# A change to a kernel

A Trainium2 kernel in raw Bass. Each change is traced through the code before it is run; then its result is given, and at the end why.

## The inputs

From the reference program:

~~~python
kernel_name = 'mk_perceiver_d2_seqx_r2_e4c3b0'
~~~

The reference program's inputs, by name, type and shape:

~~~text
x: float32 [1, 512, 512]
ctx_1024: float32 [1, 8192, 512]
mask_BxS2_bk0: bool [1, 8192]
mask_Bx1xSxS2_ik1: int32 [1, 1, 512, 8192]
L0_xattn_Wq: float32 [512, 512]
L0_xattn_bq: float32 [512]
L0_xattn_Wkv: float32 [1024, 512]
L0_xattn_bkv: float32 [1024]
L0_xattn_qn_w: float32 [32]
L0_xattn_qn_b: float32 [32]
L0_xattn_kn_w: float32 [32]
L0_xattn_kn_b: float32 [32]
L0_xattn_Wo: float32 [512, 512]
L0_xattn_bo: float32 [512]
L0_attn_w_qkv: float32 [512, 1536]
L0_attn_b_qkv: float32 [1536]
L0_attn_w_out: float32 [512, 512]
L0_attn_b_out: float32 [512]
L0_ffn_router: float32 [512, 8]
L0_ffn_W1: float32 [8, 512, 2048]
L0_ffn_W2: float32 [8, 2048, 512]
L1_xattn_Wq: float32 [512, 512]
L1_xattn_bq: float32 [512]
L1_xattn_Wk: float32 [512, 512]
L1_xattn_bk: float32 [512]
L1_xattn_Wv: float32 [512, 512]
L1_xattn_bv: float32 [512]
L1_xattn_Wo: float32 [512, 512]
L1_xattn_bo: float32 [512]
L1_attn_cantor_coords: float32 [1024]
L1_attn_Wq: float32 [512, 512]
L1_attn_Wk: float32 [512, 512]
L1_attn_Wv: float32 [512, 512]
L1_attn_Wo: float32 [512, 512]
L1_attn_bo: float32 [512]
L1_ffn_Wg: float32 [512, 8]
L1_ffn_W1: float32 [8, 512, 1024]
L1_ffn_W2: float32 [8, 1024, 512]
~~~

## The kernel

This version passes the check below. Parts that the changes do not touch are left out, as marked.

~~~python
from contextlib import ExitStack
import numpy as np
import concourse.bass as bass
from concourse import mybir
F32 = mybir.dt.float32
BF16 = mybir.dt.bfloat16
I32 = mybir.dt.int32
U8 = mybir.dt.uint8
ALU = mybir.AluOpType
ACT = mybir.ActivationFunctionType
AX = mybir.AxisListType
P = 128
D = 512
T = 512
NQ = T // P
DC = D // P
H = 16
HD = D // H
# ... lines 19 to 21 left out
NB = S2 // KB
KT_ = KB // P
E = 8
NR = 15
# ... lines 26 to 33 left out
C_N0, C_L0, C_N1, C_L1, C_NR, C_E, C_M = 0, 1, 32, 33, 64, 65, 81
def consts():
# ... lines 36 to 42 left out
    c = {"ident": np.eye(P), "group_mean": (p[:, None] // HD == p[None, :] // HD) / HD,
         "before": (p[:, None] < p[None, :]) * 1.0, "upto": (p[:, None] <= p[None, :]) * 1.0,
         "ones": np.ones((P, P)), "ramp": np.tile(p[None, :], (P, 1)) * 1.0,
# ... lines 46 to 66 left out
    for _ in range(3):
# ... lines 68 to 70 left out
class Attention:
    def __init__(self, name, wq, wk, wv, wo, bo, fixed=None, count=None, norm=False, row_mask=False,
                 keys_begun=False, lists=None):
# ... lines 74 to 78 left out
        self.keys_begun = keys_begun
# ... lines 80 to 95 left out
def wait_alone(eng, sem, value):
    eng.wait_ge(sem, value)
    eng.sem_inc(UNWAITED[0], 1)
def raised(nc, m, loops, further={}):
    fresh, m.fresh = m.fresh, []
    if not loops:
        return 0
    for j, sem in enumerate(fresh):
        (nc.gpsimd, nc.sync, nc.vector)[j % 3].sem_inc(sem, 1 + further.get(sem, 0))
    nc.all_engine_barrier()
    return 1
# ... lines 107 to 124 left out
def active_blocks(nc, m, tag, count):
    weights_loaded = m.sem(tag + "_wk")
    steps_done, products_done, loaded = m.sem(tag + "_dve"), m.sem(tag + "_pe"), m.sem(tag + "_loaded")
    F, POS, LST = m.small[0:NB, 80:81], m.small[0:NB, 82:83], m.small[0:NB, 84:84 + NB]
    with nc.Block() as block:
        @block.sync
        def _(sp):
            sp.dma_start(m.CON[:, :, :], m.d["consts"].rearrange("p (k n) -> p k n", n=P)).then_inc(loaded, 16)
            sp.dma_start(m.KMW[0:NB, :], m.d["keymask"]).then_inc(loaded, 16)
            sp.wait_ge(loaded, 32)
            for t, src in ((m.VT[:, :, :], m.d["vectors"].rearrange("p (v c) -> p v c", c=4)),
                           (m.X[:, :, :], m.d["x"].rearrange("(t p) d -> p t d", p=P))):
                sp.dma_start(t, src).then_inc(loaded, 16)
            sp.dma_start(m.WK[:, :, :], m.d["L0x_wk"].rearrange("(c p) n -> p c n", p=P)).then_inc(weights_loaded, 16)
            sp.wait_ge(loaded, 64)
        @block.vector
        def _(dve):
            v = nc.vector
            v.memset(m.CTL[:, :], 0).then_inc(steps_done, 1)
            v.memset(m.MINUS1[:, :], -1.0).then_inc(steps_done, 1)
            dve.wait_ge(loaded, 32)
            v.tensor_copy(m.IDB[:, :], m.ident[:, :]).then_inc(steps_done, 1)
            v.tensor_reduce(F, m.KM[0:NB, 0:KB], AX.X, ALU.max).then_inc(steps_done, 1)
            v.memset(m.ONEB[:, :], 1.0).then_inc(steps_done, 1)
            v.tensor_copy(m.PICK[:, :], m.pick.to_broadcast([P, P])).then_inc(steps_done, 1)
            dve.wait_ge(steps_done, 6)
            v.tensor_scalar(F, F, 0.0, None, ALU.is_gt).then_inc(steps_done, 1)
            dve.wait_ge(products_done, 1)
            v.tensor_copy(POS, m.bank[2][0:NB, 0:1]).then_inc(steps_done, 1)
            dve.wait_ge(steps_done, 8)
            v.tensor_scalar(LST, m.ramp[0:NB, 1:NB + 1], POS, F, ALU.is_equal, ALU.mult).then_inc(steps_done, 1)
            dve.wait_ge(products_done, 2)
            v.tensor_copy(m.CTL[0:1, count:count + 1 + NB], m.bank[3][0:1, 0:1 + NB]).then_inc(steps_done, 1)
            dve.wait_ge(steps_done, 10)
            dve.wait_ge(weights_loaded, 16)
            centre(dve, v, m.WK, m.small[:, 0:DC * H], steps_done, 10)
            dve.wait_ge(steps_done, 13)
        @block.tensor
        def _(pe):
            t = nc.tensor
            pe.wait_ge(loaded, 32)
            pe.wait_ge(steps_done, 7)
            t.matmul(m.bank[2][0:NB, 0:1], m.upto[0:NB, 0:NB], F, start=True, stop=True).then_inc(products_done, 1)
            pe.wait_ge(steps_done, 9)
            t.matmul(m.bank[3][0:1, 0:1], m.ones[0:NB, 0:1], F, start=True, stop=True)
            t.matmul(m.bank[3][0:1, 1:1 + NB], m.index[0:NB, 0:1], LST, start=True, stop=True).then_inc(products_done, 1)
def unmasked_blocks(nc, m, tag, unmasked, count):
    steps_done, products_done = m.sem(tag + "_dve"), m.sem(tag + "_pe")
    F, POS, LST, RF = m.small[0:NB, 80:81], m.small[0:NB, 82:83], m.small[0:NB, 84:84 + NB], m.small[:, 116:120]
# ... lines 174 to 199 left out
        def tensor(pe):
            t = nc.tensor
            pe.wait_ge(steps_done, 4)
            for q in range(NQ):
                t.matmul(m.bank[0][0:NB, 0:1], unmasked[:, q, :], m.ones[:, 0:1], start=q == 0, stop=q == NQ - 1)
            for q in range(NQ):
                t.matmul(m.bank[0][0:NB, 1 + q:2 + q], m.ones[:, 0:NB], RF[:, q:q + 1], start=False, stop=True,
                         skip_group_check=True)
            for q in range(NQ):
                last = t.matmul(m.bank[1][:, q * P:(q + 1) * P], m.RA[:, q:q + 1].to_broadcast([P, P]), m.ident[:, :],
                                start=True, stop=True)
            last.then_inc(products_done, 1)
            pe.wait_ge(steps_done, 9)
            t.matmul(m.bank[2][0:NB, 0:1], m.upto[0:NB, 0:NB], F, start=True, stop=True).then_inc(products_done, 1)
            pe.wait_ge(steps_done, 11)
            t.matmul(m.bank[3][0:1, 0:1], m.ones[0:NB, 0:1], F, start=True, stop=True)
            t.matmul(m.bank[3][0:1, 1:1 + NB], m.index[0:NB, 0:1], LST, start=True, stop=True).then_inc(products_done, 1)
    return Parts
def normalised_rows(nc, m, tag):
    steps_done, std_ready, transposed, copied = m.sem(tag + "_ln"), m.sem(tag + "_ln_sqrt"), m.sem(tag + "_ln_tr"), m.sem(tag + "_ln_xnt")
    ST, MV, SD = m.small[:, 0:24], m.small[:, 24:32], m.small[:, 32:36]
    class Parts:
        ready = copied
        @staticmethod
        def vector(dve):
            v = nc.vector
            for t in range(NQ):
                v.bn_stats(ST[:, 6 * t:6 * t + 6], m.X[:, t, :]).then_inc(steps_done, 1)
            dve.wait_ge(steps_done, 4)
            for t in range(NQ):
                v.bn_aggr(MV[:, 2 * t:2 * t + 2], ST[:, 6 * t:6 * t + 6]).then_inc(steps_done, 1)
            dve.wait_ge(steps_done, 8)
            v.tensor_scalar(SD, MV.rearrange("p (t k) -> p t k", k=2)[:, :, 1], 1e-5, None, ALU.add).then_inc(steps_done, 1)
            dve.wait_ge(std_ready, 1)
            v.reciprocal(SD, SD).then_inc(steps_done, 1)
            dve.wait_ge(steps_done, 10)
            for t in range(NQ):
                v.tensor_scalar(m.XN[:, t, :], m.X[:, t, :], MV[:, 2 * t:2 * t + 1], SD[:, t:t + 1],
                                ALU.subtract, ALU.mult).then_inc(steps_done, 1)
        @staticmethod
        def vector_copies(dve):
            v = nc.vector
            for c in (0, 2):
                dve.wait_ge(transposed, c + 1)
                v.tensor_copy(m.XNT[:, c, :], m.bank[c][:, :]).then_inc(copied, 1)
        @staticmethod
        def root(act):
            act.wait_ge(steps_done, 9)
            nc.scalar.activation(SD, SD, ACT.Sqrt).then_inc(std_ready, 1)
        @staticmethod
        def copies(act):
            for c in (1, 3):
                act.wait_ge(transposed, c + 1)
                nc.scalar.activation(m.XNT[:, c, :], m.bank[c][:, :], ACT.Copy).then_inc(copied, 1)
        @staticmethod
        def tensor(pe):
            pe.wait_ge(steps_done, 14)
            for c in range(DC):
                for t in range(NQ):
# ... lines 259 to 264 stand in the diff
    dve.wait_ge(steps_done, k + 1)
    v.tensor_scalar(MW, MW, 1.0 / HD, None, ALU.mult).then_inc(steps_done, 1)
    dve.wait_ge(steps_done, k + 2)
    v.tensor_tensor(Wg, Wg, MW.unsqueeze(2).to_broadcast([P, DC * H, HD]), ALU.subtract).then_inc(steps_done, 1)
    return k + 3
def rows(g, n=HD):
    return slice(HD * g, HD * g + n)
# ... lines 272 to 278 stand in the diff
    wq_loaded, wv_loaded = (m.sem(f"{n}_w{x}") for x in "qv")
    steps_done, centred = m.sem(n + "_dve"), m.sem(n + "_centred")
# ... lines 281 to 297 left out
    KSRC, VSRC = (m.CT, m.CTV) if dyn else (m.XNT, m.XNT)
# ... lines 299 to 312 left out
    begun = L.keys_begun
    B = raised(nc, m, dyn, {context_loaded: 16, k_projected: DC, k_read: DC, keys_final: DC} if begun else {})
# ... lines 315 to 325 left out
    with nc.Block() as block:
        @block.sync
        def _(sp):
            nb = blocks_to_do(sp, m, L)
            def load_context(j, t, sem):
                sp.dma_start(t[:, :, :], m.d["ctx"][block_of(sp, j)].rearrange("a p c k -> (a p) c k")).then_inc(sem, 16)
# ... lines 332 to 398 left out
        def _(pe):
# ... lines 400 to 513 left out
                last.then_inc(biases_read, 1)
            if not begun:
# ... lines 516 to 527 stand in the diff
                def query_variances(first):
                    pe.wait_ge(q_read, first + 2)
# ... lines 530 to 562 left out
        def _(act):
# ... lines 564 to 597 left out
            def squared_query(c):
# ... lines 599 to 601 left out
                a.activation(QF[:, c, :], m.bank[c % 2], ACT.Identity, bias=b).then_inc(q_read, 1)
            def query_roots(first):
                act.wait_ge(q_variance, first // 2 + 1)
                s = slice(HD * first, HD * (first + 2))
                a.activation(m.RSTDQ[s, :], m.bank[6 + first // 2][s, :], ACT.Sqrt, bias=m.EPS[s, :]).then_inc(q_root, 1)
# ... lines 607 to 610 left out
            if not dyn:
                act.wait_ge(steps_done, 2)
                for c in range(DC):
                    keys(0, c)
                    scaled_query(c)
# ... lines 616 to 622 stand in the diff
                for c in range(DC):
# ... lines 624 to 630 stand in the diff
                query_roots(0)
                squared_query(2)
# ... lines 633 to 684 left out
        def _(pool):
# ... lines 686 to 710 left out
        def _(dve):
# ... lines 712 to 766 left out
            if norm:
                v.memset(m.EPS[:, :], 1e-6).then_inc(steps_done, 1)
                for b in ("qn_w", "qn_b"):
                    v.tensor_scalar(m.vec(b), m.vec(b), SCALE, None, ALU.mult).then_inc(steps_done, 1)
                dve.wait_ge(biases_read, 1)
                for j, b in enumerate((L.bq, L.bk)):
                    v.tensor_tensor(m.vec(b), m.vec(b), m.bank[5][:, 4 * j:4 * j + 4], ALU.subtract).then_inc(steps_done, 1)
            elif not dyn:
                v.tensor_scalar(m.vec(L.bq), m.vec(L.bq), SCALE, None, ALU.mult).then_inc(steps_done, 1)
            else:
                v.tensor_scalar(m.RAROWS[:, :], m.RAROW[:, :], SCALE, None, ALU.mult).then_inc(steps_done, 1)
            if not dyn:
                dve.wait_ge(steps_done, 2)
                if U:
# ... lines 781 to 791 stand in the diff
                def invert_query(first):
                    dve.wait_ge(q_root, first + 2 + first // 2 + 1)
                    s = m.RSTDQ[HD * first:HD * (first + 2), :]
                    v.reciprocal(s, s).then_inc(q_inverse, 1)
                def scale_query(c):
                    dve.wait_ge(q_spread, c + 1)
                    v.tensor_tensor(QF[:, c, :], QF[:, c, :], m.bank[2 + c], ALU.mult).then_inc(q_scaled, 1)
                for half in range(2):
                    dve.wait_ge(scores_ready, B + half + 1)
                    s = m.KW[:, 2 * half:2 * half + 2, :]
                    v.tensor_tensor(s, s, m.pair[1 + half], ALU.mult).then_inc(scores_taken, 1)
# ... lines 803 to 821 left out
def shifts(nc, m, L):
    n = L.name
    steps_done, transposed, cleared, shifts_written = (m.sem(n + x) for x in ("_shift_dve", "_shift_tr", "_shift_zero", "_shift_copied"))
    R, PART = m.small[:, 0:64], m.MXB
    parts = m.NMX.rearrange("p (a w) -> p a w", w=HD)
    class Parts:
        flags = steps_done
        flags_at = 11
        ready = shifts_written
# ... lines 831 to 836 left out
        def vector(dve):
# ... lines 838 to 848 left out
            if L.row_mask:
                F = m.small[0:1, 64:64 + NB]
# ... lines 851 to 858 left out
        def scalar(act):
            for c in (1, 3):
                act.wait_ge(transposed, c + 1 + L.row_mask)
                nc.scalar.activation(m.SHIFT[:, c, :], m.bank[c], ACT.Copy).then_inc(shifts_written, 1)
        @staticmethod
        def tensor(pe):
            if L.row_mask:
                nc.tensor.matmul(m.bank[4][0:1, 0:NQ * NB], m.ones[:, 0:1], m.SUMS[:, :, :], start=True, stop=True).then_inc(transposed, 1)
            pe.wait_ge(steps_done, 10)
            for c in range(DC):
                for q in range(NQ):
                    at = (q * DC + c) * P
                    last = nc.tensor.transpose(m.bank[c][:, q * P:(q + 1) * P], m.NMX[:, at:at + P], m.ident[:, :])
                last.then_inc(transposed, 1)
    return Parts
def project_out(nc, m, L, router_loaded):
# ... lines 875 to 885 stand in the diff
            sp.dma_start(WO[:, :, :], m.d[L.wo].rearrange("(c p) n -> p c n", p=P)).then_inc(m.wo_loaded, 16)
            sp.dma_start(m.RAROWS[:, :], m.d["bo"][L.bo]).then_inc(m.wo_loaded, 16)
        @staticmethod
        def tensor(pe, sum_taken, sums, added_up, additions):
# ... lines 890 to 897 left out
            for half in HALVES:
                pe.wait_ge(inverted, 1 + (half is HALVES[1]))
                for c in range(DC):
                    for g in range(G):
                        last = t.matmul(m.bank[SPREAD[c]][rows(g), half], m.chunk_rows[rows(g), rows(c)], INV[rows(g), half],
                                        start=True, stop=True)
# ... lines 904 to 918 stand in the diff
                last.then_inc(logits_done, 1)
            pe.wait_ge(m.wo_loaded, 32)
            if router_loaded is not None:
# ... lines 922 to 926 left out
            for q in range(NQ):
# ... lines 928 to 931 left out
                last.then_inc(output_ready, 1)
# ... lines 933 to 941 stand in the diff
            pool.wait_ge(m.wo_loaded, 32)
            for q in range(NQ):
                nc.gpsimd.tensor_tensor(m.X[:, q, :], m.X[:, q, :], m.RAROWS[:, :], ALU.add).then_inc(x_added, 1)
        @staticmethod
        def scalar(act):
            a = nc.scalar
            a.activation(m.WARM[:, :], m.ones[0:1, 0:1], ACT.Sqrt)
# ... lines 949 to 965 stand in the diff
            dve.wait_ge(denominators, 1)
            for half in HALVES:
                v.reciprocal(INV[:, half], m.bank[0][:, half]).then_inc(inverted, 1)
            for c in range(DC):
                dve.wait_ge(spread, DC + c + 1)
                v.tensor_tensor(m.OACC[:, c, :], m.OACC[:, c, :], m.bank[SPREAD[c]], ALU.mult).then_inc(normalised, 1)
            dve.wait_ge(x_added, NQ)
            for q in range(NQ):
# ... lines 974 to 990 stand in the diff
def weighted_values(nc, m, L, weights):
    M = shifts(nc, m, L)
    slots_cleared, next_loaded = m.sem(L.name + "_slots"), m.sem(L.name + "_next")
# ... lines 994 to 998 left out
    steps = [(c, k) for c in range(DC) for k in range(KT_)]
    NS = len(steps)
    dyn = L.fixed is None
# ... lines 1002 to 1004 left out
    B = raised(nc, m, dyn, {product_done: NP - 1, sum_taken: NP - 1, added_up: 1})
# ... lines 1006 to 1009 left out
    with nc.Block() as block:
        @block.sync
        def _(sp):
            nb = blocks_to_do(sp, m, L)
            def load_mask(j):
                b = sp.value_load(m.CTL[0:1, (bass.ds(j + (L.count + 1), 1) if not isinstance(j, int) else slice(j + L.count + 1, j + L.count + 2))],
                                  min_val=0, max_val=NB - 1)
# ... lines 1017 to 1049 left out
        def _(pe):
# ... lines 1051 to 1128 left out
        def _(pool):
            M.gpsimd(pool)
            O.gpsimd(pool)
        @block.scalar
        def _(act):
            nb = blocks_to_do(act, m, L)
            a = nc.scalar
            def exponentials(i, s):
                c, k = steps[s]
                q0, q1 = L.queries_of[kt[k]]
                act.wait_ge(product_done, tile_free(i, s))
                act.wait_ge(sum_taken, tile_free(i, s))
                for half in range(2):
                    act.wait_ge(scores_ready, (i * NS + s) * 2 + half + 1 + B)
                    a.activation(m.PE_[:, s % NP, 2 * half:2 * half + 2, q0:q1], m.pair[(2 * s + half) % 3][:, :, q0:q1],
                                 ACT.Exp).then_inc(exp_ready, 1)
            def body(i):
                a.activation(m.WARM[:, :], m.MINUS1[0:1, :], ACT.Exp)
                for s in range(NS):
                    exponentials(i, s)
            M.scalar(act)
            over_blocks(act, L, nb, body)
            O.scalar(act)
        @block.vector
        def _(dve):
# ... lines 1154 to 1164 left out
            def body(i):
# ... lines 1166 to 1172 left out
                for s, (c, k) in enumerate(steps):
# ... lines 1174 to 1182 left out
                    else:
                        v.tensor_tensor(dst, dst, m.PE_[:, s % NP, :, q0:q1], ALU.add).then_inc(sum_taken, 1)
# ... lines 1185 to 1194 left out
            over_blocks(dve, L, nb, body)
            O.vector(dve)
# ... lines 1197 to 1215 stand in the diff
    ONE = [s[:, 32:64], s[:, 64:96]]
    T1, T2 = s[:, 96:128], s[:, 128:160]
    MM = [s[:, 160:164], s[:, 164:168]]
    IX, AA, BB = s[:, 168:172], s[:, 172:176], s[:, 176:180]
    SM = s[:, 180:212]
# ... lines 1221 to 1226 stand in the diff
        return x.unsqueeze(2).to_broadcast([P, NQ, E])
    ramp8 = m.ramp[:, 0:E].unsqueeze(1).to_broadcast([P, NQ, E])
    GW = m.GW[:, :].rearrange("p (t k) -> p t k", k=2)
    GS = m.GS[:, :].rearrange("p (t k) -> p t k", k=2)
# ... lines 1231 to 1233 left out
    XE = m.KF[:, :, :].rearrange("p c n -> p (c n)")[:, 0:DC * RS].rearrange("p (c n) -> p c n", n=RS)
    EX = m.V[:, :, :].rearrange("p c n -> p (c n)")[:, 0:8 * RS].rearrange("p (a b n) -> p a b n", a=2, b=2)
    HS = m.PB[:, :, :, :].rearrange("p a b n -> p (a b n)")[:, 0:4 * NF * RS].rearrange("p (a n) -> p a n", n=RS)
# ... lines 1237 to 1242 stand in the diff
    slots = (NR + 1) * RS
    XS, YS = (t[0:slots, :].rearrange("(r s) d -> r s d", s=RS) for t in (m.XS, m.YS))
    with nc.Block() as block:
        @block.vector
        def _(dve):
            v = nc.vector
            m.steps = 0
            def do(ins):
                m.steps += 1
                ins.then_inc(steps_done, 1)
                dve.wait_ge(steps_done, m.steps)
# ... lines 1254 to 1277 left out
            dve.wait_ge(products_done, 1)
# ... lines 1279 to 1284 left out
            def one_hot(e):
                for q in range(NQ):
                    do(v.tensor_scalar(HOT[:, e, q, :], m.wide_ramp[:, 0:RS], RK[:, E * q + e:E * q + e + 1],
                                       SM[:, E * q + e:E * q + e + 1], ALU.is_equal, ALU.mult))
            one_hot(0)
            m.mark["hot"] = m.steps
# ... lines 1291 to 1296 stand in the diff
            one_hot(1)
            m.mark["hot1"] = m.steps
            do(v.tensor_scalar(T2, RK, float(RS), None, ALU.is_ge))
# ... lines 1300 to 1312 left out
            dve.wait_ge(products_done, 3)
# ... lines 1314 to 1321 left out
            else:
                dve.wait_ge(exp_ready, 1)
                do(v.tensor_scalar(BB, AA, 1.0, None, ALU.add))
# ... lines 1325 to 1330 stand in the diff
                    for k in range(NF):
                        out = HS[:, 4 * k:4 * k + 4, :].rearrange("p (a b) n -> p a (b n)", a=2)
                        ex = EX[:, k % 2]
                        if relu2:
# ... lines 1335 to 1337 left out
                            v.tensor_tensor(out, ex, ex, ALU.mult).then_inc(hidden_copied, 1)
# ... lines 1339 to 1346 stand in the diff
                        dve.wait_ge(extra_stored, i * 16 + B)
# ... lines 1348 to 1361 stand in the diff
                sp.dma_start(W1[k], m.d[w1][e, k].rearrange("a p c n -> (a p) c n")).then_inc(w1_loaded[k], 16)
            def load_w2(e, k):
                sp.dma_start(W2[k], m.d[w2][e, k].rearrange("a p c n -> (a p) c n")).then_inc(w2_loaded[k], 16)
            for k in range(NF):
                load_w1(slice(0, 1), k)
            for k in range(NF):
# ... lines 1368 to 1374 stand in the diff
            nr = sp.value_load(m.CTL[0:1, C_NR:C_NR + 1], min_val=0, max_val=NR)
            with sp.Fori(0, NR) as i:
                with sp.If(i < nr):
                    with sp.If(i + 1 < nr):
# ... lines 1379 to 1381 left out
                            load_w1(e, k)
# ... lines 1383 to 1388 stand in the diff
            for q in range(NQ):
                for k in range(2):
                    j = 2 * q + k
# ... lines 1392 to 1398 stand in the diff
            for q in range(NQ):
                for k in range(2):
                    j = 2 * q + k
                    nc.gpsimd.indirect_dma_start(GY[:, j, :], None, m.YS[:, :],
                                                 bass.IndirectOffsetOnAxis(ap=m.GSI[:, j:j + 1], axis=0)).then_inc(gathered[j], 16)
            pool.wait_ge(gathered[2 * NQ - 1], 16)
        @block.scalar
        def _(act):
            act.wait_ge(steps_done, m.mark["exp"])
# ... lines 1408 to 1411 left out
            act.wait_ge(steps_done, m.mark["counted"])
            nr = act.value_load(m.CTL[0:1, C_NR:C_NR + 1], min_val=0, max_val=NR)
            with act.Fori(0, NR) as i:
                with act.If(i < nr):
# ... lines 1416 to 1420 left out
                    with act.If(i + 1 < nr):
                        at = nc.s_assert_within(i, 0, NR - 2, skip_runtime_bounds_check_because="inside If(i + 1 < nr)")
                        act.wait_ge(scattered, 2 * NQ * 16)
                        wait_alone(act, transposed, i + 2 + B)
# ... lines 1425 to 1445 stand in the diff
            pe.wait_ge(steps_done, m.mark["selected"])
            for q in range(NQ):
                last = t.matmul(m.bank[6][0:E, 0:1], r3(SM)[:, q, :], m.ones[:, 0:1], start=q == 0, stop=q == NQ - 1)
            t.matmul(m.bank[7][:, 0:NQ * E], m.before[:, :], SM, start=True, stop=False, skip_group_check=True)
            for b in range(NQ - 1):
                last = t.matmul(m.bank[7][:, E * (b + 1):NQ * E].rearrange("p (t e) -> p t e", e=E), m.ones[:, :],
                                r3(SM)[:, b:b + 1, :].to_broadcast([P, NQ - 1 - b, E]), start=False, stop=b == NQ - 2,
                                skip_group_check=True)
            last.then_inc(products_done, 1)
# ... lines 1455 to 1461 stand in the diff
                    for q in range(NQ):
                        last = t.matmul(out, m.XN[:, q, d * P:(d + 1) * P], HOT[:, e, q, :], start=q == 0, stop=q == NQ - 1)
                last.then_inc(transposed, 1)
            pe.wait_ge(steps_done, m.mark["hot"])
            hot_rows(0)
            pe.wait_ge(steps_done, m.mark["of_round"])
            t.matmul(m.bank[6][0:1, 0:16], m.ones[0:E, 0:1], LE, start=True, stop=True).then_inc(products_done, 1)
            def transposes(i):
                pe.wait_ge(rows_loaded, (i - 1) * (32 if XTRA else 16) + B)
                for d in range(DC):
                    out = tokens[:, d // 2, (d % 2) * RS:(d % 2) * RS + RS]
                    last = t.transpose(out[:, 0:P], ROWS[:, d * P:(d + 1) * P], m.ident[:, :])
                    if XTRA:
                        last = t.transpose(out[:, P:RS], ROWSX[:, d * P:(d + 1) * P], m.ident[0:XTRA, 0:XTRA])
                last.then_inc(transposed, 1)
            pe.wait_ge(steps_done, m.mark["counted"])
            nr = pe.value_load(m.CTL[0:1, C_NR:C_NR + 1], min_val=0, max_val=NR)
            with pe.Fori(0, NR) as i:
                with pe.If(i < nr):
                    pe.wait_ge(tokens_copied, i + 1 + B)
                    for k in range(NF):
                        pe.wait_ge(w1_loaded[k], i * 16 + 16 + B)
                        pe.wait_ge(hidden_copied, i * NF + max(0, k - 1) + B)
                        for f in range(4):
                            out = hidden[k % 2][:, f // 2, (f % 2) * RS:(f % 2) * RS + RS]
                            for d in range(DC):
                                last = t.matmul(out, W1[k][:, d, f * P:(f + 1) * P], XE[:, d, :], start=d == 0, stop=d == DC - 1)
                        last.then_inc(hidden_ready[k], 1)
                    with pe.If(i < 1):
# ... lines 1491 to 1497 stand in the diff
                    for k in range(NF):
# ... lines 1499 to 1512 left out
                        t.matmul(YXB[0:XTRA, :], m.fold[:, 0:XTRA], YX4, start=True, stop=True).then_inc(extra_summed, 1)
# ... lines 1514 to 1522 stand in the diff
        m.d = d
        m.mark = {}
        def sb(name, shape, dt=F32):
            return ctx.enter_context(nc.sbuf_tensor(name, shape, dt))
        m.open_sems, m.fresh = [], []
        def sem(name):
            m.open_sems.append(nc.alloc_semaphore(name=name))
            m.fresh.append(m.open_sems[-1])
            return m.open_sems[-1]
# ... lines 1532 to 1535 left out
        m.sem = sem
        m.X, m.XN, m.XNT = sb("X", [P, NQ, D]), sb("XN", [P, NQ, D]), sb("XNT", [P, DC, T])
        m.BIG = sb("BIG", [P, 8 * DC * KB])
        m.KF, m.CT, m.V = sb("KF", [P, DC, KB]), sb("CT", [P, DC, KB]), sb("V", [P, KT_, D])
        m.PB, m.PS = sb("PB", [P, 2, G, T]), sb("PS", [P, G, T])
        m.ACC = sb("ACC", [P, 2, DC, T])
        m.OACC, m.DACC = m.ACC[:, 0], m.ACC[:, 1]
# ... lines 1543 to 1554 left out
        m.WQ, m.WK, m.WV = (sb(x, [P, DC, D]) for x in ("WQ", "WK", "WV"))
        m.MASK = sb("MASK", [P, 2, NQ, KB])
# ... lines 1557 to 1569 left out
        m.GS, m.GW, m.GSI = sb("GS", [P, 2 * NQ]), sb("GW", [P, 2 * NQ]), sb("GSI", [P, 2 * NQ], I32)
# ... lines 1571 to 1573 left out
        m.small, m.CTL = sb("small", [P, 264]), sb("CTL", [1, C_M + NB + 1], I32)
        tiles = {k: m.CON[:, i, :] for i, k in enumerate(CONST)}
        m.ident, m.gmean, m.before, m.upto, m.ones, m.ramp, m.rows, m.chunk_cols, m.head_cols, m.head_rows, m.chunk_rows = (
            tiles[k] for k in CONST)
# ... lines 1578 to 1582 left out
        banks = ctx.enter_context(nc.psum_tensor("banks", [P, 8, 512], F32))
        m.bank = [banks[:, i, :] for i in range(8)]
# ... lines 1585 to 1587 left out
        m.XS, m.YS = (nc.dram_tensor(x, ((NR + 1) * (P + HD), D), F32, kind="Internal").ap() for x in ("x_slots", "y_slots"))
# ... lines 1589 to 1598 left out
        layer_done()
        attention(nc, m, L1x, ((m.WK, "L1a_wk"), (m.WQ, "L1a_wq")))
# ... lines 1601 to 1613 stand in the diff
    d = {"x": a["x"][0]}
    d["ctx"] = a["ctx_1024"][0].reshape(NB, KB, DC, P).transpose(0, 3, 2, 1)
# ... lines 1616 to 1656 left out
~~~

## The check

Each version is built for the chip and then run in the instruction-level simulator with its race detector on. The run must end, and the outputs must be finite and agree with the reference within bounds. A version can fail by a data race, a semaphore race, a deadlock, NaN or inf, wrong values, a read of memory that it has not written, or a refusal by the build. The simulator fills memory that was never written with NaN and refuses most reads of bytes that still belong to an earlier tile. The race detector takes semaphore waits and drains, with what follows from them, as order. Queue order serves between TensorE's matmuls and transposes, except in the row-tile case below; on another engine it does not order a compute instruction's write after an earlier compute instruction's read, whatever the distance. It also counts as data races, when nothing orders them, two engines on one PSUM bank and 32-partition quadrant, reads included; two matmuls from different row tiles of one tiling mode into one bank and quadrant; and two Pool instructions in which different Q7 cores both read or both write the same 16 partitions, the cores being counted from each operand's start partition. A wait on an engine's compute instruction covers its earlier compute instructions. Most reads of SBUF or PSUM bytes last written under another tensor's name are refused, padding included.

## Change 1, to the kernel above

~~~diff
--- before.py
+++ after.py
@@ -259,6 +259,43 @@
                     last = nc.tensor.transpose(m.bank[c][:, t * P:(t + 1) * P], m.XN[:, t, c * P:(c + 1) * P], m.ident[:, :])
                 last.then_inc(transposed, 1)
     return Parts
+def normalised_tiles(nc, m, n, turned):
+    steps_done, std_ready, transposed, copied = (m.sem(n + x) for x in ("_ln", "_ln_sqrt", "_ln_tr", "_ln_xnt"))
+    ST, MV, SD = m.small[:, 0:24], m.small[:, 24:32], m.small[:, 32:36]
+    STEPS = 5
+    class Parts:
+        ready = copied
+        @staticmethod
+        def vector(dve, q):
+            v = nc.vector
+            v.bn_stats(ST[:, 6 * q:6 * q + 6], m.X[:, q, :]).then_inc(steps_done, 1)
+            dve.wait_ge(steps_done, STEPS * q + 1)
+            v.bn_aggr(MV[:, 2 * q:2 * q + 2], ST[:, 6 * q:6 * q + 6]).then_inc(steps_done, 1)
+            dve.wait_ge(steps_done, STEPS * q + 2)
+            v.tensor_scalar(SD[:, q:q + 1], MV[:, 2 * q + 1:2 * q + 2], 1e-5, None, ALU.add).then_inc(steps_done, 1)
+            dve.wait_ge(std_ready, q + 1)
+            v.reciprocal(SD[:, q:q + 1], SD[:, q:q + 1]).then_inc(steps_done, 1)
+            dve.wait_ge(steps_done, STEPS * q + 4)
+            v.tensor_scalar(m.XN[:, q, :], m.X[:, q, :], MV[:, 2 * q:2 * q + 1], SD[:, q:q + 1],
+                            ALU.subtract, ALU.mult).then_inc(steps_done, 1)
+            if q == NQ - 1:
+                dve.wait_ge(steps_done, STEPS * NQ)
+        @staticmethod
+        def root(act, q):
+            act.wait_ge(steps_done, STEPS * q + 3)
+            nc.scalar.activation(SD[:, q:q + 1], SD[:, q:q + 1], ACT.Sqrt).then_inc(std_ready, 1)
+        @staticmethod
+        def copy(act, q):
+            act.wait_ge(transposed, q + 1)
+            nc.scalar.activation(m.XNT[:, :, q * P:(q + 1) * P], m.bank[turned[q]].rearrange("p (c n) -> p c n", n=P),
+                                 ACT.Copy).then_inc(copied, 1)
+        @staticmethod
+        def turn(pe, q):
+            pe.wait_ge(steps_done, STEPS * q + STEPS)
+            for c in range(DC):
+                last = nc.tensor.transpose(m.bank[turned[q]][:, c * P:(c + 1) * P], m.XN[:, q, c * P:(c + 1) * P], m.ident[:, :])
+            last.then_inc(transposed, 1)
+    return Parts
 def centre(dve, v, W, MW, steps_done, k):
     Wg = W[:, :, :].rearrange("p c (h f) -> p (c h) f", f=HD)
     v.tensor_reduce(MW, Wg, AX.X, ALU.add).then_inc(steps_done, 1)
@@ -272,7 +309,7 @@
 def row_maxima(nc, m, L):
     n = L.name + "_max"
     dyn, norm = L.fixed is None, L.norm
-    N = normalised_rows(nc, m, n) if dyn else None
+    N = normalised_rows(nc, m, n) if dyn and not L.keys_begun else None
     U = unmasked_blocks(nc, m, n + "_blocks", m.UNMASKED[:, :, :], L.lists) if L.lists is not None else None
     whole = dyn and not L.row_mask
     counting = norm
@@ -516,12 +553,13 @@
                 all_keys(0, range(DC))
             if norm:
                 variances(0)
-            N.tensor(pe)
             if not begun:
+                N.tensor(pe)
                 pe.wait_ge(wq_loaded, 16)
             if norm:
                 pe.wait_ge(centred, 3)
-            pe.wait_ge(N.ready, DC)
+            if not begun:
+                pe.wait_ge(N.ready, DC)
             all_queries(0)
             all_queries(1)
             if norm:
@@ -616,7 +654,8 @@
                 for kb in range(KT_):
                     values(0, kb)
                 return
-            N.root(act)
+            if not begun:
+                N.root(act)
             if norm:
                 act.wait_ge(steps_done, 6)
             if not begun:
@@ -624,7 +663,8 @@
                     keys(0, c)
             if norm:
                 key_roots(0)
-            N.copies(act)
+            if not begun:
+                N.copies(act)
             if norm:
                 squared_query(0)
                 squared_query(1)
@@ -781,11 +821,13 @@
                     U.vector(dve)
                 maxima(0, False)
                 return
-            N.vector(dve)
+            if not begun:
+                N.vector(dve)
             if norm:
                 dve.wait_ge(wq_loaded, 16)
                 centre(dve, v, m.WQ, m.small[:, 96:96 + DC * H], centred, 0)
-            N.vector_copies(dve)
+            if not begun:
+                N.vector_copies(dve)
             if norm:
                 for part in range(4):
                     invert(0, part)
@@ -875,11 +917,10 @@
     n = L.name + "_out"
     denominators, inverted, spread = (m.sem(n + x) for x in ("_den", "_inv", "_spread"))
     normalised, chunk_ready, output_ready, x_added = (m.sem(n + x) for x in ("_norm", "_biased", "_proj", "_x"))
-    steps_done, std_ready, transposed, copied = (m.sem(n + x) for x in ("_ln", "_ln_sqrt", "_ln_tr", "_ln_xnt"))
     m.wo_loaded, logits_done = m.sem(n + "_wo"), m.sem(n + "_logits")
-    ST, MV, SD = m.small[:, 0:24], m.small[:, 24:32], m.small[:, 32:36]
-    INV, SPREAD, OUT, TURNED = m.DACC[:, 0, :], (1, 2, 3, 4), (5, 6, 7, 0), (1, 2, 3, 4)
-    WO, STEPS, HALVES = m.WV, 5, (slice(0, T // 2), slice(T // 2, T))
+    INV, SPREAD, OUT = m.DACC[:, 0, :], (1, 2, 3, 4), (5, 6, 7, 0)
+    WO, HALVES = m.WV, (slice(0, T // 2), slice(T // 2, T))
+    N = normalised_tiles(nc, m, n, SPREAD)
     class Parts:
         @staticmethod
         def load_output_weights(sp):
@@ -904,15 +945,10 @@
                     last.then_inc(spread, 1)
             def project(q, c):
                 return t.matmul(m.bank[OUT[q]], m.OACC[:, c, q * P:(q + 1) * P], WO[:, c, :], start=c == 0, stop=c == DC - 1)
-            def turn(q):
-                pe.wait_ge(steps_done, STEPS * q + STEPS)
-                for c in range(DC):
-                    last = t.transpose(m.bank[TURNED[q]][:, c * P:(c + 1) * P], m.XN[:, q, c * P:(c + 1) * P], m.ident[:, :])
-                last.then_inc(transposed, 1)
             def logits(q):
                 if router_loaded is None:
                     return
-                pe.wait_ge(copied, q + 1)
+                pe.wait_ge(N.ready, q + 1)
                 for d in range(DC):
                     last = t.matmul(m.bank[OUT[0]][:, E * q:E * q + E], m.XNT[:, d, q * P:(q + 1) * P], m.WR[:, d, :],
                                     start=d == 0, stop=d == DC - 1)
@@ -933,9 +969,9 @@
                 if q > 1:
                     logits(q - 2)
                 if q:
-                    turn(q - 1)
+                    N.turn(pe, q - 1)
             logits(NQ - 2)
-            turn(NQ - 1)
+            N.turn(pe, NQ - 1)
             logits(NQ - 1)
         @staticmethod
         def gpsimd(pool):
@@ -949,17 +985,12 @@
             for c in range(DC):
                 act.wait_ge(normalised, c + 1)
                 a.activation(m.OACC[:, c, :], m.OACC[:, c, :], ACT.Identity, bias=m.vec(L.bv)[:, c:c + 1]).then_inc(chunk_ready, 1)
-            def copy(q):
-                act.wait_ge(transposed, q + 1)
-                a.activation(m.XNT[:, :, q * P:(q + 1) * P], m.bank[TURNED[q]].rearrange("p (c n) -> p c n", n=P),
-                             ACT.Copy).then_inc(copied, 1)
             for q in range(NQ):
-                act.wait_ge(steps_done, STEPS * q + 3)
-                a.activation(SD[:, q:q + 1], SD[:, q:q + 1], ACT.Sqrt).then_inc(std_ready, 1)
+                N.root(act, q)
                 if q:
-                    copy(q - 1)
-            copy(NQ - 1)
-            act.wait_ge(copied, NQ)
+                    N.copy(act, q - 1)
+            N.copy(act, NQ - 1)
+            act.wait_ge(N.ready, NQ)
         @staticmethod
         def vector(dve):
             v = nc.vector
@@ -974,17 +1005,7 @@
                 dve.wait_ge(output_ready, q + 1)
                 v.tensor_tensor(m.X[:, q, :], m.X[:, q, :], m.bank[OUT[q]], ALU.add).then_inc(x_added, 1)
                 dve.wait_ge(x_added, NQ + q + 1)
-                v.bn_stats(ST[:, 6 * q:6 * q + 6], m.X[:, q, :]).then_inc(steps_done, 1)
-                dve.wait_ge(steps_done, STEPS * q + 1)
-                v.bn_aggr(MV[:, 2 * q:2 * q + 2], ST[:, 6 * q:6 * q + 6]).then_inc(steps_done, 1)
-                dve.wait_ge(steps_done, STEPS * q + 2)
-                v.tensor_scalar(SD[:, q:q + 1], MV[:, 2 * q + 1:2 * q + 2], 1e-5, None, ALU.add).then_inc(steps_done, 1)
-                dve.wait_ge(std_ready, q + 1)
-                v.reciprocal(SD[:, q:q + 1], SD[:, q:q + 1]).then_inc(steps_done, 1)
-                dve.wait_ge(steps_done, STEPS * q + 4)
-                v.tensor_scalar(m.XN[:, q, :], m.X[:, q, :], MV[:, 2 * q:2 * q + 1], SD[:, q:q + 1],
-                                ALU.subtract, ALU.mult).then_inc(steps_done, 1)
-            dve.wait_ge(steps_done, STEPS * NQ)
+                N.vector(dve, q)
             if router_loaded is not None:
                 dve.wait_ge(logits_done, NQ)
     return Parts
@@ -1197,19 +1218,23 @@
 def attention(nc, m, L, weights):
     row_maxima(nc, m, L)
     weighted_values(nc, m, L, weights)
-def mixture(nc, m, tag, w1, w2, F, RS, probs, relu2, following=None):
+def mixture(nc, m, tag, w1, w2, F, RS, probs, relu2, following=None, result=None):
     NF = F // KB
     XTRA = RS - P
     steps_done, products_done, exp_ready = (m.sem(tag + x) for x in ("_rt_dve", "_rt_pe", "_rt_act"))
     scattered, gathered = m.sem(tag + "_scattered"), [m.sem(f"{tag}_gathered{j}") for j in range(2 * NQ)]
     next_loaded, next_keys, next_copied = (m.sem(f"{tag}_next{x}") for x in ("_loaded", "_keys", "_copied"))
+    N = normalised_tiles(nc, m, tag + "_next", (2, 3, 4, 5)) if following else None
+    shares_turned, shares_copied, last_ready, out_stored = (m.sem(tag + x) for x in ("_share_tr", "_share_in", "_last", "_out"))
     m.fresh = []
     w1_loaded, w2_loaded, hidden_ready, w2_used = ([m.sem(f"{tag}_{x}_{k}") for k in range(NF)] for x in ("w1", "w2", "h", "used"))
     rows_loaded, transposed, tokens_copied = (m.sem(tag + x) for x in ("_rows", "_tr", "_tokens"))
     activated, hidden_copied, extra_ready, extra_copied = (m.sem(tag + x) for x in ("_sigmoid", "_act", "_extra", "_extra_in"))
     extra_summed, output_copied, extra_output_copied = (m.sem(tag + x) for x in ("_folded", "_yout", "_yextra"))
     output_stored, extra_stored = m.sem(tag + "_ystored"), m.sem(tag + "_xstored")
-    B = raised(nc, m, True)
+    unstored = 16 if result is not None else 0
+    B = raised(nc, m, True, {output_stored: unstored})
+    BO = B + unstored
     x_added = m.sem(tag + "_xadd")
     s = m.small
     LG = s[:, 0:32]
@@ -1221,6 +1246,7 @@
     NE, RD, CU = s[0:E, 212:213], s[0:E, 213:214], s[0:E, 214:215]
     LE = s[0:E, 216:232]
     RK = s[:, 232:264]
+    REL, LB = T1[:, 8:16], T1[:, 16:17]
     def r3(x):
         return x.rearrange("p (t e) -> p t e", e=E)
     def bc(x):
@@ -1237,6 +1263,8 @@
     Y, YX4, YX = m.PS[:, 0, :], m.PS[:, 1, :], m.PS[0:XTRA, 2, :]
     GY = m.ACC[:, :, :, :].rearrange("p a c n -> p (a c) n")
     HOT = m.ACC[:, :, :, :].rearrange("p a c n -> p (a c n)")[:, 0:2 * NQ * RS].rearrange("p (e q n) -> p e q n", e=2, q=NQ)
+    SHARE, SHARE1, SHARES = m.PS[:, 2, :], m.PS[:, 3, 0:P], m.PS[:, 1, :]
+    KSRC, NEXT = m.MASK[:, 0], (0, 1, 6, 7)
     hidden = [m.pair[j][:, :, 0:2 * RS] for j in range(2)]
     tokens = m.pair[2][:, :, 0:2 * RS]
     YB, YXB = m.bank[6], m.bank[7]
@@ -1291,6 +1319,7 @@
             dve.wait_ge(products_done, 2)
             do(v.tensor_scalar(m.CTL[0:1, C_NR:C_NR + 1], m.bank[3][0:1, 16:17], float(E), None, ALU.add))
             m.mark["counted"] = m.steps
+            do(v.tensor_copy(LB, m.bank[3][:, 16:17]))
             do(v.tensor_scalar(CU, m.bank[3][0:E, 0:1], float(E), None, ALU.add))
             do(v.tensor_scalar(LE, m.ramp[0:E, 0:16], CU, None, ALU.is_ge))
             m.mark["of_round"] = m.steps
@@ -1325,6 +1354,26 @@
                 do(v.reciprocal(BB, BB))
                 do(v.tensor_copy(GW[:, :, 0], BB))
                 do(v.tensor_tensor(GW[:, :, 1], AA, BB, ALU.mult))
+            def shares_of_last():
+                do(v.tensor_scalar(LB, LB, float(RS), float(RS * (E - 1)), ALU.mult, ALU.add))
+                do(v.tensor_scalar(REL, m.GS[:, :], LB, None, ALU.subtract))
+                for q in range(NQ):
+                    j = 2 * q
+                    do(v.tensor_scalar(SHARE[:, q * P:(q + 1) * P], m.ramp[:, :], REL[:, j:j + 1], m.GW[:, j:j + 1],
+                                       ALU.is_equal, ALU.mult))
+                    do(v.tensor_scalar(SHARE1, m.ramp[:, :], REL[:, j + 1:j + 2], m.GW[:, j + 1:j + 2],
+                                       ALU.is_equal, ALU.mult))
+                    do(v.tensor_tensor(SHARE[:, q * P:(q + 1) * P], SHARE[:, q * P:(q + 1) * P], SHARE1, ALU.add))
+                do(v.scalar_tensor_tensor(m.GW[:, :], REL, 0.0, m.GW[:, :], ALU.is_lt, ALU.mult))
+                m.mark["shared"] = m.steps
+            def add_gathered(q):
+                for k in range(2):
+                    j = 2 * q + k
+                    dve.wait_ge(gathered[j], 16)
+                    if j:
+                        dve.wait_ge(x_added, j)
+                    v.scalar_tensor_tensor(m.X[:, q, :], GY[:, j, :], m.GW[:, j:j + 1], m.X[:, q, :],
+                                           ALU.mult, ALU.add).then_inc(x_added, 1)
             nr = dve.value_load(m.CTL[0:1, C_NR:C_NR + 1], min_val=0, max_val=NR)
             with dve.Fori(0, NR) as i:
                 with dve.If(i < nr):
@@ -1339,8 +1388,12 @@
                         else:
                             dve.wait_ge(activated, i * NF + k + 1 + B)
                             v.tensor_tensor(out, ex, hidden[k % 2], ALU.mult).then_inc(hidden_copied, 1)
-                    dve.wait_ge(transposed, i + 2 + B)
-                    v.tensor_copy(XE[:, :, :].rearrange("p (a c) n -> p a (c n)", a=2), tokens).then_inc(tokens_copied, 1)
+                    with dve.If(i + 1 < nr):
+                        wait_alone(dve, transposed, i + 2 + B)
+                        v.tensor_copy(XE[:, :, :].rearrange("p (a c) n -> p a (c n)", a=2), tokens).then_inc(tokens_copied, 1)
+                    if result is not None:
+                        with dve.If(i < 1):
+                            shares_of_last()
                     if XTRA:
                         dve.wait_ge(extra_ready, i + 1 + B)
                         v.tensor_copy(YX4, YXB).then_inc(extra_copied, 1)
@@ -1348,14 +1401,17 @@
                         dve.wait_ge(extra_summed, i + 1 + B)
                         v.tensor_copy(YX, YXB[0:XTRA, :]).then_inc(extra_output_copied, 1)
             for q in range(NQ):
-                for k in range(2):
-                    j = 2 * q + k
-                    dve.wait_ge(gathered[j], 16)
-                    if k:
-                        dve.wait_ge(x_added, j)
-                    v.scalar_tensor_tensor(m.X[:, q, :], GY[:, j, :], m.GW[:, j:j + 1], m.X[:, q, :],
-                                           ALU.mult, ALU.add).then_inc(x_added, 1)
-            dve.wait_ge(x_added, 2 * NQ)
+                add_gathered(q)
+                if following:
+                    dve.wait_ge(x_added, 2 * q + 2)
+                    N.vector(dve, q)
+            if result is not None:
+                dve.wait_ge(shares_turned, 1)
+                v.tensor_copy(SHARES, m.bank[0]).then_inc(shares_copied, 1)
+                for q in range(NQ):
+                    dve.wait_ge(last_ready, q + 1)
+                    dve.wait_ge(x_added, 2 * NQ + q)
+                    v.tensor_tensor(m.X[:, q, :], m.X[:, q, :], m.bank[2 + q], ALU.add).then_inc(x_added, 1)
         @block.sync
         def _(sp):
             def load_w1(e, k):
@@ -1368,7 +1424,7 @@
                 load_w2(slice(0, 1), k)
             if following:
                 b = bass.ds(sp.value_load(m.CTL[0:1, following.count + 1:following.count + 2], min_val=0, max_val=NB - 1), 1)
-                sp.dma_start(m.XNT[:, :, :], m.d["ctx"][b].rearrange("a p c k -> (a p) c k")).then_inc(next_loaded, 16)
+                sp.dma_start(KSRC[:, :, :], m.d["ctx"][b].rearrange("a p c k -> (a p) c k")).then_inc(next_loaded, 16)
                 for t, src in ((m.WK, following.wk), (m.WQ, following.wq), (m.WV, following.wv)):
                     sp.dma_start(t[:, :, :], m.d[src].rearrange("(c p) n -> p c n", p=P)).then_inc(next_loaded, 16)
             sp.wait_ge(steps_done, m.mark["listed"])
@@ -1383,6 +1439,11 @@
                         for k in range(NF):
                             wait_alone(sp, w2_used[k], i + 1 + B)
                             load_w2(e, k)
+            if result is not None:
+                for q in range(NQ):
+                    wait_alone(sp, x_added, 2 * NQ + q + 1)
+                    sp.dma_start(result[q * P:(q + 1) * P, :], m.X[:, q, :]).then_inc(out_stored, 16)
+                sp.wait_ge(out_stored, NQ * 16)
         @block.gpsimd
         def _(pool):
             pool.wait_ge(steps_done, m.mark["slots"])
@@ -1392,7 +1453,7 @@
                     nc.gpsimd.indirect_dma_start(m.XS[:, :], bass.IndirectOffsetOnAxis(ap=m.GSI[:, j:j + 1], axis=0),
                                                  m.XN[:, q, :], None).then_inc(scattered, 16)
             pool.wait_ge(steps_done, m.mark["listed"])
-            nr = pool.value_load(m.CTL[0:1, C_NR:C_NR + 1], min_val=0, max_val=NR)
+            nr = pool.value_load(m.CTL[0:1, C_NR:C_NR + 1], min_val=E, max_val=NR)
             if XTRA:
                 wait_alone(pool, extra_stored, nr * 16 + B)
             wait_alone(pool, output_stored, nr * 16 + B)
@@ -1425,21 +1486,31 @@
                         act.dma_start(ROWS, XS[bass.ds(at + 2, 1), 0:P, :].rearrange("a s d -> (a s) d")).then_inc(rows_loaded, 16)
                         if XTRA:
                             act.dma_start(ROWSX, XS[bass.ds(at + 2, 1), P:RS, :].rearrange("a s d -> (a s) d")).then_inc(rows_loaded, 16)
-                    act.wait_ge(output_stored, i * 16 + B)
+                    act.wait_ge(output_stored, i * 16 + BO)
                     act.wait_ge(w2_used[NF - 1], i + 1 + B)
                     nc.scalar.activation(Y, YB, ACT.Copy).then_inc(output_copied, 1)
                     wait_alone(act, output_copied, i + 1 + B)
-                    act.dma_start(YS[bass.ds(i, 1), 0:P, :].rearrange("a s d -> (a s) d"), Y).then_inc(output_stored, 16)
+                    def store():
+                        act.dma_start(YS[bass.ds(i, 1), 0:P, :].rearrange("a s d -> (a s) d"), Y).then_inc(output_stored, 16)
+                    if result is None:
+                        store()
+                    else:
+                        with act.If(i + 1 < nr):
+                            store()
                     if XTRA:
                         wait_alone(act, extra_output_copied, i + 1 + B)
                         act.dma_start(YS[bass.ds(i, 1), P:RS, :].rearrange("a s d -> (a s) d"), YX).then_inc(extra_stored, 16)
             if following:
-                act.wait_ge(tokens_copied, nr + 1 + B)
+                act.wait_ge(tokens_copied, nr + B)
                 for c in range(DC):
                     act.wait_ge(next_keys, c + 1)
-                    nc.scalar.activation(m.KF[:, c, :], m.bank[c], ACT.Identity,
+                    nc.scalar.activation(m.KF[:, c, :], m.bank[NEXT[c]], ACT.Identity,
                                          bias=m.vec(following.bk)[:, c:c + 1]).then_inc(next_copied, 1)
+                    N.root(act, c)
+                for q in range(NQ):
+                    N.copy(act, q)
                 act.wait_ge(next_copied, DC)
+                act.wait_ge(N.ready, NQ)
         @block.tensor
         def _(pe):
             t = nc.tensor
@@ -1455,7 +1526,7 @@
             pe.wait_ge(steps_done, m.mark["rounds"])
             t.matmul(m.bank[3][0:E, 0:1], m.upto[0:E, 0:E], RD, start=True, stop=True)
             t.matmul(m.bank[3][:, E:2 * E], RD.to_broadcast([E, P]), m.before[0:E, 0:E], start=True, stop=True)
-            t.matmul(m.bank[3][0:1, 16:17], RD, m.ones[0:E, 0:1], start=True, stop=True).then_inc(products_done, 1)
+            t.matmul(m.bank[3][:, 16:17], RD.to_broadcast([E, P]), m.ones[0:E, 0:1], start=True, stop=True).then_inc(products_done, 1)
             def hot_rows(e):
                 for d in range(DC):
                     out = tokens[:, d // 2, (d % 2) * RS:(d % 2) * RS + RS]
@@ -1491,7 +1562,8 @@
                         pe.wait_ge(steps_done, m.mark["hot1"])
                         hot_rows(1)
                     with pe.If(i >= 1):
-                        transposes(i + 1)
+                        with pe.If(i + 1 < nr):
+                            transposes(i + 1)
                     pe.wait_ge(output_copied, i + B)
                     if XTRA:
                         pe.wait_ge(extra_output_copied, i + B)
@@ -1514,9 +1586,22 @@
             if following:
                 pe.wait_ge(next_loaded, 64)
                 for c in range(DC):
+                    if c >= 2:
+                        pe.wait_ge(output_copied, nr + B)
+                        pe.wait_ge(extra_output_copied, nr + B)
                     for k in range(DC):
-                        last = t.matmul(m.bank[c], m.WK[:, k, c * P:(c + 1) * P], m.XNT[:, k, :], start=k == 0, stop=k == DC - 1)
+                        last = t.matmul(m.bank[NEXT[c]], m.WK[:, k, c * P:(c + 1) * P], KSRC[:, k, :], start=k == 0, stop=k == DC - 1)
                     last.then_inc(next_keys, 1)
+                for q in range(NQ):
+                    N.turn(pe, q)
+            if result is not None:
+                for q in range(NQ):
+                    last = t.transpose(m.bank[0][:, q * P:(q + 1) * P], SHARE[:, q * P:(q + 1) * P], m.ident[:, :])
+                last.then_inc(shares_turned, 1)
+                pe.wait_ge(shares_copied, 1)
+                pe.wait_ge(output_copied, nr + B)
+                for q in range(NQ):
+                    t.matmul(m.bank[2 + q], SHARES[:, q * P:(q + 1) * P], Y, start=True, stop=True).then_inc(last_ready, 1)
 def build(nc, d, out):
     with ExitStack() as ctx:
         m = Chip()
@@ -1601,13 +1686,7 @@
         layer_done()
         attention(nc, m, Attention("L1a", "L1a_wq", "L1a_wk", "L1a_wv", "L1a_wo", 3, fixed=1), ((m.WR, "L1f_router"),))
         layer_done()
-        mixture(nc, m, "L1f", "L1f_w1", "L1f_w2", 1024, P, True, True)
-        stored = m.sem("stored")
-        with nc.Block() as block:
-            @block.sync
-            def _(sp):
-                sp.dma_start(out.rearrange("(t p) d -> p t d", p=P), m.X[:, :, :]).then_inc(stored, 16)
-                sp.wait_ge(stored, 16)
+        mixture(nc, m, "L1f", "L1f_w1", "L1f_w2", 1024, P, True, True, result=out)
         layer_done()
 def laid_out(i):
     a = {k: np.asarray(v) for k, v in i.items()}
~~~

### Trace

1. The hunks in order.
- `normalised_tiles` is factored out of `project_out`. It uses `small[:, 0:36]`, XN, XNT, four turn banks and four semaphores.
- `row_maxima` drops its normalisation when `keys_begun`.
- `project_out` calls the helper with banks 1 to 4.
- `mixture` gains `result`, N on banks (2,3,4,5), four share semaphores, `BO`, and REL and LB inside T1. It also gains SHARE, SHARE1 and SHARES in PS, and KSRC in MASK.
- DVE gets the LB copy, `shares_of_last`, a token copy under `If(i + 1 < nr)`, `add_gathered`, and final adds from banks 2 to 5.
- SP loads the context into KSRC and stores the result per tile.
- Pool's `min_val` becomes E.
- Act skips the last Y store when a result is given, and uses banks NEXT.
- PE broadcasts the round count, skips the last `transposes`, and adds turns and share products.
- `build` drops its own output store.

2. `project_out`: TURNED was (1,2,3,4), the same as SPREAD. The helper counts five steps per tile: stats, aggregate, add, reciprocal after `std_ready`, subtract. For q=3 the turn waits for 20, which is the DVE total. This is equivalent to the old code.

3. `row_maxima` with keys begun: does anything printed still use N? `tensor`, `root`, `copies`, `vector`, `vector_copies` and `N.ready` are all guarded. XNT is now filled in the mixture by four `N.copy` calls, and Act waits for `N.ready` of NQ. The name N is safe on the printed lines.

4. Mixture with `following`, banks: keys c=0,1 go to banks 0 and 1, whose hidden values were consumed in the last round. Keys c=2,3 go to banks 6 and 7 after `output_copied` and `extra_output_copied` reach nr+B. Turns go to banks 2 to 5, after the hidden and token reads. Act does key c, then root c. DVE tile q needs only the gathers and root q, and PE turns after all the keys. No cycle appears.

5. `output_stored` with a result: B is 1 and `raised` adds 1+16=17. Act waits `i * 16 + BO`, which is 17 at i=0 and 33 at i=1. At i=nr-1 it is 16(nr-1)+17, reached by nr-1 stores. Pool waits 16nr+1, the same number. The skipped store is exactly replaced by the seed.

6. `tokens_copied`: the first copy lies in left-out lines and gives 1+B. The loop then adds nr-1, so Act's `nr + B` is met. The last-round XE reads by PE precede `w2_used`, which Act has waited on before it overwrites KF.

7. Shares: the new matmul gives the sum of RD on all partitions. LB becomes RS·sum + RS·(E-1) = RS·(nr-1), the base of the last round. SHARE is written in round 0, and the later `hidden_copied` waits cover it for PE. The transpose makes SHARES [slot, token], and the product with Y gives [token, D]. Y is covered by `output_copied` at nr+B. Bank 0 and banks 2 to 5 were consumed. DVE waits `last_ready`, and SP waits `x_added` at 8+q+1. The shapes and counts hold. Whether left-out lines overwrite T1[:, 16:17] between the LB copy and its use cannot be told.

8. Gathers in the result mixture: rows of the last round are no longer stored in YS, yet `gathered[j]` still reads them. `ALU.is_lt` sets their weight to 0, but 0 times NaN would stay NaN. The earlier mixture wrote at least 8·160=1280 slots of YS, so stale finite rows cover a last round that starts below that. With nr=12 the last round starts at 11·128=1408. Whether that is written depends on the earlier round count, or on a clear in left-out lines. This stays a possible fault.

9. Waits lost with the removed last transpose: does every ROWS load still have a waiter? Act, in `If(i + 1 < nr)`, still issues `act.dma_start(ROWS, XS[bass.ds(at + 2, 1), ...])` for i=0..nr-2, which is nr-1 loads. With nr=8, loads at i=0..6 fetch rounds 2 to 8. PE's `transposes(i)` waits `(i - 1) * (32 if XTRA else 16) + B`. Before, PE ran `transposes(2)` to `transposes(8)`, the last waiting for seven loads. Now `If(i + 1 < nr)` stops at `transposes(7)`, which waits for six. The seventh load, XS[8] into ROWS, has no printed waiter.

10. Does another wait cover it? Pool waits for `output_stored` and `extra_stored`, from later DMAs on Act's queue. The Trainium skill (DMA: Bandwidth & Descriptors) says completion is not FIFO per issuing engine, and only the full semaphore count shows that a DMA's data landed. Act's own `wait_alone(act, transposed, i + 2 + B)` precedes the issue. The next DVE and PE waits concern tokens from older rounds. None covers the last load.

11. Is there a later conflicting access? The final mixture scatters into the same `m.XS` and loads its rows again through ROWS, while the first mixture's last load reads XS and writes ROWS with nothing ordering it. ROWS's definition is left out, but XS is certainly shared: `m.XS` is one DRAM tensor for both mixtures. A drain of Act does not wait for a DMA's data by the rule in step 10. `layer_done` is left out, so a hidden DMA wait there cannot be excluded.

12. Weighing: the store count, banks, share algebra and key staging close. The orphaned row load happens in every run of the first mixture and meets later XS and ROWS accesses before the unwritten-YS possibility in the last mixture. The expected outcome is a data race. The main doubt is whether the detector treats Act's later waited stores as covering the earlier load.

Verdict before the run: it fails with a data race (chance of passing: 42 in 100).

### Result

The version passed the check. It also gave the right result on a Trainium2 chip.

## Why change 1 passed

A near version failed with a data race:

~~~text
PsumBankConflict: PSUM bank conflict (core 0): PE WRITE(banks) and the earlier Activation READ(banks) both use PSUM bank 2, partitions 0-31, and nothing orders them: the earlier instruction is Activation instruction #436 and engine PE is only synchronized with Activation instructions through #435.
Prior Instruction I-5682 : ACT Activation wait:S[L0f_next_ln_tr]>=1 out=[dt.float32@XNT_set:[[2048, 128], [512, 4], [1, 128]]] in=[dt.float32@banks_set+1024:[[4096, 128], [1, 512]], 0, 1, 0] func=ActivationFunctionType.Copy  update:S[L0f_next_ln_xnt]++1
[cut]
~~~

From that version to this one (the hunks that bear on the fault; 4 others are left out):

~~~diff
--- before.py
+++ after.py
@@ -1219,5 +1219,5 @@
     row_maxima(nc, m, L)
     weighted_values(nc, m, L, weights)
-def mixture(nc, m, tag, w1, w2, F, RS, probs, relu2, following=None, out=None):
+def mixture(nc, m, tag, w1, w2, F, RS, probs, relu2, following=None, result=None):
     NF = F // KB
     XTRA = RS - P
@@ -1392,5 +1392,5 @@
                         wait_alone(dve, transposed, i + 2 + B)
                         v.tensor_copy(XE[:, :, :].rearrange("p (a c) n -> p a (c n)", a=2), tokens).then_inc(tokens_copied, 1)
-                    if out is not None:
+                    if result is not None:
                         with dve.If(i < 1):
                             shares_of_last()
@@ -1406,5 +1406,5 @@
                     dve.wait_ge(x_added, 2 * q + 2)
                     N.vector(dve, q)
-            if out is not None:
+            if result is not None:
                 dve.wait_ge(shares_turned, 1)
                 v.tensor_copy(SHARES, m.bank[0]).then_inc(shares_copied, 1)
@@ -1595,5 +1595,5 @@
                 for q in range(NQ):
                     N.turn(pe, q)
-            if out is not None:
+            if result is not None:
                 for q in range(NQ):
                     last = t.transpose(m.bank[0][:, q * P:(q + 1) * P], SHARE[:, q * P:(q + 1) * P], m.ident[:, :])
~~~

The easiest place to break is the new flag that decides who runs the share work. Directly in PE's function stands `out = hidden[k % 2]...`, and directly in DVE's stands `out = HS[...]`; the `out = tokens[...]` lines are in PE's helpers and are local to those. By Python's scoping rule, which decides the case, an assigned name is local to its whole function. In the near version `if out is not None:` in those two functions therefore tested a PSUM or SBUF slice, never the argument, and was true for L0f as well.

For L0f, PE then went on after `N.turn(pe, q)` to the share transposes and `t.matmul(m.bank[2 + q], ...)`. At q=0 that writes bank 2, which `N.copy(act, 0)` reads as `turned[0]`. The message names that copy: Activation #436, waiting on `L0f_next_ln_tr`, updating `L0f_next_ln_xnt`. PE's instruction is cut off; it is likely this matmul. PE knew Activation only through #435, likely the last root, learnt through the DVE steps. Nothing made PE wait on `N.ready`.

`result` is assigned in no printed nested function, so in L0f it is None and the block is absent. In L1f `following` is None, so no such copy exists. There `shares_copied` orders the earlier DVE reads of the banks before the matmuls, and `output_copied` orders Activation's write of Y before them.

The trace in hindsight. Steps 10 to 12 went wrong. Step 9 is right: there are nr-1 loads, the last `transposes` waits for nr-2, and the last load has no waiter on its own semaphore. Step 10 then took "not FIFO per issuing engine" as closing the question. The same DMA page says that a semaphore increment lands only after every earlier write from that SDMA engine, across queues, and its failing example is a later k = 1 DMA.

The last load in `If(i + 1 < nr)` is followed on Act's queue by a 128-partition YS store, so likely k = 16 on both. Pool waits for the full `output_stored` count, which by that rule covers the load. So "None covers the last load" in step 10 and "with nothing ordering it" in step 11 are false, and the data race expected in step 12 rested on them. How the detector ordered it is not shown; it reported no race.

Steps 4 and 7 checked banks separately for L0f and L1f, but no step asked whether `result` is the argument in each nested function, nor noted the local `out` beside it.

The possible fault in step 8, a zero weight on an unwritten YS row, is not excluded by this one pass; other routings are not run.

To carry over. When a change adds an argument that nested engine functions test, check that none of them assigns the same name. When a DMA loses its own waiter, check whether a later waited DMA on the same queue uses all the same SDMA engines before calling it unordered.
